# A change to a kernel

A Trainium2 kernel in Tile for eight cores. Each change is traced through the code before it is run; then its result is given, and at the end why.

## The inputs

From the reference program:

~~~python
kernel_name = 'mk_flamingo_gated_d1_seqx_r4_92b591'
~~~

The reference program's inputs, by name, type and shape, before any split over the cores:

~~~text
x: bfloat16 [8, 100, 1024]
ctx_4096: bfloat16 [8, 361, 1024]
g_xattn: bfloat16 [1]
g_ffn: bfloat16 [1]
L0_ffn_W_gate: bfloat16 [1024, 8]
L0_ffn_b_gate: bfloat16 [8]
L0_ffn_W_e: bfloat16 [8, 1024, 1024]
L0_ffn_b_e: bfloat16 [8, 1024]
~~~

## The kernel

This version passes the check below.

~~~python
from concourse import bass, mybir
from concourse.libnrt import get_dma_mask_from_physical, logical_to_physical_core_id, PhysicalAddress
from concourse.kernels.custom_comms.operand import DstId, remote_transfer
BF = mybir.dt.bfloat16
F32 = mybir.dt.float32
ALU = mybir.AluOpType
ACT = mybir.ActivationFunctionType
AX = mybir.AxisListType
ALL = ("core_a", "core_b", "hbm")
NT = 100
NK = 361
D = 1024
NE = 8
C = 64
KC = D // 128
KT = ((0, 128), (128, 128), (256, 105))
EPS = 1e-5
HH = D // 2
QS = ((0, 256), (256, 256))
EORD = (0, 2, 4, 6, 1, 3, 5, 7)
EARLY = 4
OVE = [mybir.EngineType.PE, mybir.EngineType.Activation, mybir.EngineType.DVE]
def input_shard_spec():
    return {
        "x": (ALL, None, None),
        "ctx_4096": (ALL, None, None),
        "L0_ffn_W_e": (None, None, "hbm"),
        "L0_ffn_b_e": (None, "hbm"),
    }
def _bits(mask, n, skip=0):
    e = [i for i in range(16) if mask >> i & 1][skip:skip + n]
    assert len(e) == n
    return sum(1 << i for i in e)
class Peers:
    def __init__(self, arm):
        self.rank = arm.logical % NE
        base = arm.logical - self.rank
        self.me = arm.pa
        self.pa = []
        for r in range(NE):
            ph = logical_to_physical_core_id(base + r, arm.pa.node_id, trn_type="TRN2")
            self.pa.append(PhysicalAddress.from_phys(ph))
        assert self.pa[self.rank].phys == arm.pa.phys, (self.pa[self.rank].phys, arm.pa.phys)
    def mask(self, r):
        return get_dma_mask_from_physical(self.me.phys, self.pa[r].phys)
    def id(self, r):
        return DstId(rid=self.pa[r].rid, pnc=self.pa[r].pnc)
def kernel(tc, ins, outs):
    nc = tc.nc
    x, ctx = ins["x"], ins["ctx_4096"]
    Wg, bg = ins["L0_ffn_W_gate"], ins["L0_ffn_b_gate"]
    We, be = ins["L0_ffn_W_e"], ins["L0_ffn_b_e"]
    gx, gf = ins["g_xattn"], ins["g_ffn"]
    out = outs[0]
    with (
        tc.sbuf_pool(name="sb", bufs=1) as sb,
        tc.psum_pool(name="ps", bufs=1) as ps,
    ):
        def T(shape, dt, name):
            return sb.tile(shape, dt, name=name)
        def pm(name="m"):
            return ps.tile([128, 512], F32, tag="m", bufs=4, name=name)
        def pa(shape, name, dt=BF):
            return ps.tile(shape, dt, tag="ta", bufs=2, name=name)
        def pd(shape, name, dt=BF):
            return ps.tile(shape, dt, tag="td", bufs=2, name=name)
        xc_m = T([NT, D], BF, "xc_m")
        pk_m = T([NT, 16], F32, "pk_m")
        x1h = T([NT, 2, HH], F32, "x1h")
        og = [[T([NT, 4, 2, w], BF, f"og{q}{b}") for b in range(2)] for q, (o, w) in enumerate(QS)]
        with tc.collective(
            replica_groups=[list(range(NE))],
            shared_outs=[xc_m[:], pk_m[:], x1h[:]] + [g[:] for gs in og for g in gs], sems=8,
        ) as cc:
            s_xn, s_pk, s_x1 = cc.sems[0:3]
            s_g0 = cc.sems[3]
            s_g1 = [cc.sems[4:6], cc.sems[6:8]]
            with tc.manual_schedule(engines={mybir.EngineType.PE, mybir.EngineType.Activation, mybir.EngineType.DVE, mybir.EngineType.SP}):
                x_sb = T([NT, D], BF, "x_sb")
                ctx_sb = T([128, 3, D + 18], BF, "ctx_sb")
                w_sb = T([128, NE, KC, HH], BF, "w_sb")
                wg_sb = T([128, KC, 9], BF, "wg_sb")
                b_sb = T([128, NE, HH], BF, "b_sb")
                be_sb = T([128, HH], BF, "be_sb")
                sm = T([128, 16], BF, "sm")
                gate = T([1, 2], BF, "gate")
                ones = T([128, 512], BF, "ones")
                pk = T([NT, 16], F32, "pk")
                nc.vector.memset(pk[:], 0.0)
                P_POS = lambda t: t[:].bitcast(BF)[:, 0:NE]
                P_MSK = lambda t: t[:].bitcast(BF)[:, NE:2 * NE]
                P_STD = lambda t: t[:].bitcast(BF)[:, 2 * NE:2 * NE + 2]
                P_RS = lambda t: t[:, NE + 1:NE + 2]
                wt = T([128, 1], F32, "wt")
                nc.vector.memset(wt[:], 0.0)
                nc.vector.memset(ones[:], 1.0)
                ident = T([128, 128], BF, "ident")
                nc.gpsimd.affine_select(ident[:], ones[:, 0:128], pattern=[[1, 128]], compare_op=ALU.is_equal, fill=0.0, base=0, channel_multiplier=-1)
                nc.vector.memset(be_sb[:], 0.0)
                nc.vector.memset(wg_sb[:, :, 8:9], 1.0)
                nc.scalar.activation(wt[:], wt[:], ACT.Exp)
                nc.sync.dma_start(out=ctx_sb[:, 0, 0:D], in_=ctx[0, 0:128, :])
                nc.scalar.dma_start(out=x_sb[:], in_=x[0])
                for t, (o, n) in enumerate(KT):
                    if t:
                        nc.sync.dma_start(out=ctx_sb[:n, t, 0:D], in_=ctx[0, o:o + n, :])
                nc.sync.dma_start(out=wg_sb[:, :, 0:8], in_=Wg[:, :].rearrange("(p k) e -> p k e", k=KC))
                nc.gpsimd.dma_start(out=sm[:, 0:1], in_=gx[:].unsqueeze(0).broadcast_to([128, 1]))
                nc.gpsimd.dma_start(out=sm[:, 1:2], in_=gf[:].unsqueeze(0).broadcast_to([128, 1]))
                nc.gpsimd.dma_start(out=sm[:, 8:16], in_=bg[:].unsqueeze(0).broadcast_to([128, NE]))
                nc.gpsimd.dma_start(out=be_sb[0:NE], in_=be[:, :])
                def load_w(q, e):
                    o, w = QS[q]
                    nc.sync.dma_start(
                        out=w_sb[:, e, :, o:o + w], in_=We[e, :, o:o + w].rearrange("(p k) h -> p k h", k=KC)
                    )
                for e in EORD[:EARLY]:
                    load_w(0, e)
                nc.sync.dma_start(out=b_sb[:], in_=be[:, :].unsqueeze(0).broadcast_to([128, NE, HH]))
                def warm(n):
                    m = pd([128, 512], "warm", F32)
                    for _ in range(n):
                        nc.tensor.matmul(m[:], ones[:, 0:128], ones[:], start=True, stop=True)
                upper = T([128, 128], BF, "upper")
                iot = T([NT, NE, C], BF, "iot")
                nc.gpsimd.affine_select(upper[:], ones[:, 0:128], pattern=[[1, 128]], compare_op=ALU.is_gt, fill=0.0, base=0, channel_multiplier=-1)
                negc = T([128, 1], F32, "negc")
                nc.gpsimd.memset(negc[:], -float(C))
                mhalf = T([128, 1], F32, "mhalf")
                nc.gpsimd.memset(mhalf[:], -0.5)
                nc.gpsimd.iota(iot[:], pattern=[[0, NE], [1, C]], base=-128, channel_multiplier=0, allow_small_or_imprecise_dtypes=True)
                tieb = T([NT, NE], F32, "tieb")
                nc.gpsimd.iota(tieb[:], pattern=[[1, NE]], base=0, channel_multiplier=0, allow_small_or_imprecise_dtypes=True)
                ctxT = T([128, KC, 384], BF, "ctxT")
                nc.gpsimd.tensor_copy(ctxT[:, :, NK:NK + NE], wg_sb[:, :, 0:8])
                def rstd(r, var):
                    nc.gpsimd.tensor_tensor(r, var, mhalf[:NT], op=ALU.pow)
                xT = T([128, KC, NT], BF, "xT")
                NS = NK + NE
                A, S = pm("A"), pm("S")
                KA = 3
                def flip(dst, src, n, w):
                    v = src.rearrange("q (p k) -> q k p", k=KC)
                    ta = pa([128, KA, 128], "fa")
                    td = pd([128, KC - KA, 128], "fd")
                    for k in range(KC):
                        o = ta[:, k, 0:n] if k < KA else td[:, k - KA, 0:n]
                        nc.tensor.transpose(o, v[:, k], ident[:n, :n])
                    nc.scalar.copy(dst[:, 0:KA], ta[:, :, 0:n])
                    nc.vector.tensor_copy(dst[:, KA:KC], td[:, :, 0:n])
                def ctx_T(t):
                    o, n = KT[t]
                    flip(ctxT[:, :, o:o + n], ctx_sb[:n, t, 0:D], n, D)
                warm(4)
                ctx_T(0)
                flip(xT[:], x_sb[:], NT, D)
                ctx_T(1)
                ctx_T(2)
                G = pm("G")
                for t, (o, n) in enumerate(KT):
                    for k in range(KC):
                        nc.tensor.matmul(G[:n, 12 * t:12 * t + 9], ctxT[:, k, o:o + n], wg_sb[:, k], start=(k == 0), stop=(k == KC - 1))
                    if t == 1:
                        for k in range(KC):
                            nc.tensor.matmul(G[:NT, 56:57], xT[:, k], ones[:, 0:1], start=(k == 0), stop=(k == KC - 1))
                st = T([NT, 2, 6], F32, "st")
                nc.vector.bn_stats(st[:, 0], x_sb[:, 0:512])
                for t, (o, n) in enumerate(KT):
                    nc.vector.tensor_copy(ctx_sb[:n, t, D:D + 9], G[:n, 12 * t:12 * t + 9])
                for t, (o, n) in enumerate(KT):
                    nc.vector.tensor_tensor(ctx_sb[:n, t, D + 9:D + 18], G[:n, 12 * t:12 * t + 9], ctx_sb[:n, t, D:D + 9], op=ALU.subtract)
                nm = T([NT, 1], F32, "nm")
                nc.vector.tensor_scalar(nm[:], G[:NT, 56:57], -1.0 / D, None, op0=ALU.mult)
                nc.vector.bn_stats(st[:, 1], x_sb[:, 512:1024])
                mv = T([NT, 2], F32, "mv")
                nc.vector.bn_aggr(mv[:], st[:])
                ve = T([NT, 1], F32, "ve")
                nc.vector.tensor_scalar(ve[:], mv[:, 1:2], EPS, None, op0=ALU.add)
                rs = T([NT, 1], F32, "rs")
                rstd(rs[:], ve[:])
                def scores(k):
                    nc.tensor.matmul(A[:NT, 0:NS], xT[:, k], ctxT[:, k, 0:NS], start=(k == 0), stop=(k == KC - 1))
                for k in range(5):
                    scores(k)
                for t, (o, n) in enumerate(KT):
                    for v in range(2):
                        c_ = D + 8 + 9 * v
                        nc.tensor.matmul(S[:NT, o:o + n], ctx_sb[:n, t, c_:c_ + 1].broadcast_to([n, NT]), ident[:n, :n], start=(v == 0), stop=(v == 1))
                for k in range(5, KC):
                    scores(k)
                th = T([128, 2], F32, "th")
                nc.scalar.activation(th[:], sm[:, 0:2], ACT.Tanh)
                nmS = T([NT, NK], F32, "nmS")
                nc.scalar.activation(nmS[:], S[:NT, 0:NK], ACT.Copy, scale=nm[:])
                Ac = T([NT, NK], F32, "Ac")
                mx = T([NT, 1], F32, "mx")
                nc.vector.tensor_tensor_reduce(Ac[:], A[:NT, 0:NK], nmS[:], 1.0, -3.0e38, ALU.add, ALU.max, mx[:])
                nb = T([NT, 1], F32, "nb")
                nc.vector.scalar_tensor_tensor(nb[:], mx[:], -1.0, rs[:], op0=ALU.mult, op1=ALU.mult)
                for k in range(KC):
                    nc.tensor.matmul(G[:NT, 40:48], ones[:, :NT], wg_sb[:, k, 0:8], start=(k == 0), stop=(k == KC - 1))
                warm(4)
                P = T([NT, NK], BF, "P")
                Z = T([NT, 1], F32, "Z")
                nc.scalar.activation(P[:], Ac[:], ACT.Exp, bias=nb[:], scale=rs[:], accum_out=Z[:])
                xw = T([NT, NE], F32, "xw")
                sw = T([NT, NE], F32, "sw")
                t2h = T([128, 1], F32, "t2h")
                bb = T([NT, NE], F32, "bb")
                nc.vector.tensor_copy(xw[:], A[:NT, NK:NS])
                nc.vector.scalar_tensor_tensor(bb[:], tieb[:], -1e-6, sm[:NT, 8:16], op0=ALU.mult, op1=ALU.add)
                nc.vector.tensor_scalar(t2h[:], th[:, 1:2], 0.5, None, op0=ALU.mult)
                nc.vector.tensor_copy(sw[:], G[:NT, 40:48])
                PT = T([128, 3, NT], BF, "PT")
                tpa = pa([128, 2, NT], "PTa")
                tpd = pd([128, NT], "PTd")
                for t, (o, n) in enumerate(KT):
                    nc.tensor.transpose(tpa[:n, t] if t < 2 else tpd[:n], P[:, o:o + n], ident[:NT, :NT])
                warm(1)
                nc.scalar.copy(PT[:, 0:2], tpa[:])
                nc.vector.tensor_copy(PT[:KT[2][1], 2], tpd[:KT[2][1]])
                xa = T([NT, NK], F32, "xa")
                xa2 = T([NT, 1], F32, "xa2")
                nc.vector.tensor_tensor_reduce(xa[:], P[:], Ac[:], 2.0 / D, 0.0, ALU.mult, ALU.add, xa2[:])
                tz = T([NT, 1], F32, "tz")
                nc.vector.reciprocal(tz[:], Z[:])
                nc.vector.tensor_tensor(tz[:], tz[:], th[:NT, 0:1], op=ALU.mult)
                tzd = T([NT, 1], F32, "tzd")
                nc.vector.tensor_scalar(tzd[:], tz[:], 1.0 / D, None, op0=ALU.mult)
                x1 = T([NT, D], F32, "x1")
                sq = T([NT, D], BF, "sq")
                CH = ((0, 192), (192, 448), (640, 384))
                cps = []
                L = pm("L")
                def attend(o, w):
                    m = pm("c")
                    for t, (ko, n) in enumerate(KT):
                        nc.tensor.matmul(m[:NT, 0:w], PT[:n, t], ctx_sb[:n, t, o:o + w], start=(t == 0), stop=(t == 2))
                    cps.append(m)
                for t, (o, n) in enumerate(KT):
                    for v in range(2):
                        nc.tensor.matmul(L[:NT, 0:9], PT[:n, t], ctx_sb[:n, t, D + 9 * v:D + 9 * v + 9], start=(t == 0 and v == 0), stop=(t == 2 and v == 1))
                for ch in CH:
                    attend(*ch)
                warm(10)
                nmc32 = T([NT, 1], F32, "nmc32")
                nm2 = T([NT, 1], F32, "nm2")
                m2 = T([NT, 1], F32, "m2")
                vs = T([NT, 3], F32, "vs")
                tz2 = T([NT, 1], F32, "tz2")
                p0, p1, p2 = T([NT, 1], F32, "p0"), T([NT, 1], F32, "p1"), T([NT, 1], F32, "p2")
                var2 = T([NT, 1], F32, "var2")
                xc = T([NT, D], BF, "xc")
                u = T([NT, NE], F32, "u")
                u2 = T([NT, NE], F32, "u2")
                idS = [T([NT, NT + 2], BF, f"idS{b}") for b in range(2)]
                for b in range(2):
                    nc.gpsimd.tensor_copy(idS[b][:, 0:NT], ident[:NT, :NT])
                nc.vector.tensor_scalar(nmc32[:], L[:NT, 8:9], -1.0 / 32 / D, None, op0=ALU.mult)
                for i, (o, w) in enumerate(CH):
                    nc.scalar.activation(sq[:, o:o + w], cps[i][:NT, 0:w], ACT.Square, bias=nmc32[:], scale=1.0 / 32, accum_out=vs[:, i:i + 1])
                nc.vector.tensor_tensor(tz2[:], tz[:], tz[:], op=ALU.mult)
                nc.vector.scalar_tensor_tensor(p0[:], xa2[:], tz[:], ve[:], op0=ALU.mult, op1=ALU.add)
                nc.vector.scalar_tensor_tensor(m2[:], L[:NT, 8:9], tzd[:], nm[:], op0=ALU.mult, op1=ALU.subtract)
                nc.vector.scalar_tensor_tensor(u[:], L[:NT, 0:8], tz[:], xw[:], op0=ALU.mult, op1=ALU.add)
                nc.vector.tensor_scalar(nm2[:], m2[:], -1.0, None, op0=ALU.mult)
                def residual(i):
                    o, w = CH[i]
                    hs = slice(o, o + w)
                    nc.vector.scalar_tensor_tensor(x1[:, hs], cps[i][:NT, 0:w], tz[:], x_sb[:, hs], op0=ALU.mult, op1=ALU.add)
                def centre(i, eng):
                    o, w = CH[i]
                    if eng is nc.scalar:
                        nc.scalar.activation(xc[:, o:o + w], x1[:, o:o + w], ACT.Identity, bias=nm2[:])
                    else:
                        eng.tensor_scalar(xc[:, o:o + w], x1[:, o:o + w], nm2[:], None, op0=ALU.add)
                residual(0)
                nc.vector.scalar_tensor_tensor(p1[:], vs[:, 0:1], tz2[:], p0[:], op0=ALU.mult, op1=ALU.add)
                nc.vector.scalar_tensor_tensor(u2[:], sw[:], nm2[:], u[:], op0=ALU.mult, op1=ALU.add)
                nc.vector.scalar_tensor_tensor(p2[:], vs[:, 1:2], tz2[:], p1[:], op0=ALU.mult, op1=ALU.add)
                residual(1)
                nc.vector.scalar_tensor_tensor(var2[:], vs[:, 2:3], tz2[:], p2[:], op0=ALU.mult, op1=ALU.add)
                rs2 = P_RS(pk)
                rstd(rs2, var2[:])
                residual(2)
                for i in range(3):
                    centre(i, nc.scalar)
                lg = T([NT, NE], F32, "lg")
                nc.vector.scalar_tensor_tensor(lg[:], u2[:], rs2, bb[:], op0=ALU.mult, op1=ALU.add)
                t8 = T([NT, NE], F32, "t8")
                sd = T([NT, 1], F32, "sd")
                sp = P_STD(pk)
                nc.vector.tensor_tensor(sd[:], var2[:], rs2, op=ALU.mult)
                nc.vector.max(t8[:], lg[:])
                nc.vector.tensor_copy(sp[:, 0:1], sd[:])
                msk = P_MSK(pk)
                nc.vector.tensor_scalar(msk, lg[:], t8[:, 1:2], None, op0=ALU.is_ge)
                nc.tensor.matmul(L[:NT, 16:24], upper[:NT, :NT], msk, start=True, stop=True)
                warm(1)
                nc.vector.tensor_tensor(sp[:, 1:2], sd[:], sp[:, 0:1], op=ALU.subtract)
                nc.vector.scalar_tensor_tensor(P_POS(pk), msk, -128.0, L[:NT, 16:24], op0=ALU.mult, op1=ALU.add)
                nc.scalar.copy(idS[0][:, NT:NT + 2], sp)
                sel = [T([NT, NE, C], BF, "sel_o"), T([NT, NE, C], BF, "sel_m")]
                pks = (pk, pk_m)
                mT = T([128, 2, NT], BF, "mT")
                nc.gpsimd.memset(mT[:], 0.0)
                obs = [T([NT, HH], F32, f"obs{b}") for b in range(2)]
                def mask_T(b, m):
                    nc.tensor.matmul(m[:NE, 0:NT], P_MSK(pks[b]), ident[:NT, :NT], start=True, stop=True)
                    nc.scalar.copy(mT[:NE, b], m[:NE, 0:NT])
                def add_bias(b, m):
                    nc.tensor.matmul(m[:NT], mT[:, b], be_sb[:], start=True, stop=True)
                def scale_bias(b, m):
                    nc.scalar.activation(obs[b][:], m[:NT], ACT.Copy, scale=t2h[:NT])
                mo = pa([128, 512], "mo", F32)
                mask_T(0, mo)
                def make_sel(b, g, iot=iot, sel=sel):
                    v = lambda a, r: a.rearrange("q (j r) c -> q r j c", r=2)[:, r]
                    pr = P_POS(pks[b]).rearrange("q (j r) -> q r j", r=2)[:, g]
                    nc.vector.tensor_tensor(v(sel[b][:], g ^ b), v(iot[:], g), pr.unsqueeze(2).broadcast_to([NT, 4, C]), op=ALU.is_equal)
                make_sel(0, 0)
                make_sel(0, 1)
                nc.sync.dma_start(out=gate[:], in_=P_STD(pk)[0:1])
                for e in EORD[EARLY:]:
                    load_w(0, e)
                for q in range(1, len(QS)):
                    for e in EORD:
                        load_w(q, e)
                for arm in tc.SwitchCoreId([mybir.EngineType.Pool], n=512):
                    p = Peers(arm)
                    mate, hb = p.rank ^ 1, p.rank % 2
                    lo8, hi8 = _bits(p.mask(mate), 8), _bits(p.mask(mate), 8, 8)
                    def snd(sem, trs):
                        cc.remote_dma_fused([
                            remote_transfer(dst_ids=[p.id(r)], dma_engine_mask=m, remote_sem=sem.sem, src=s, dst=d)
                            for r, m, s, d in trs
                        ])
                    snd(s_xn, [(mate, lo8 | hi8, xc[:], xc_m[:])])
                    snd(s_pk, [(mate, lo8 | hi8, pk[:], pk_m[:])])
                    snd(s_x1, [
                        (p.rank, lo8, x1[:, HH * hb:HH * hb + HH], x1h[:, 0]),
                        (mate, hi8, x1[:, HH * (1 - hb):HH * (1 - hb) + HH], x1h[:, 1]),
                    ])
                xs = T([128, NE, KC, 128], BF, "xs")
                selT = T([128, 2, 4, NT], BF, "selT")
                def compact(b, g, jh, kq, dve, sel=sel, xs=xs):
                    src = (xc, xc_m)[b]
                    v = src[:].rearrange("q (p k) -> q k p", k=KC)
                    si = g if b == 0 else 1 - g
                    off = 64 * si
                    sv = sel[b][:].rearrange("q (j r) c -> q r j c", r=2)[:, si, 2 * jh:2 * jh + 2]
                    xv_ = xs[:].rearrange("p (j r) k c -> p r k j c", r=2)[:, g]
                    m = pm("xsp")
                    for kk in range(4):
                        nc.tensor.matmul(m[:, 128 * kk:128 * kk + 128], v[:, 4 * kq + kk], sv, start=True, stop=True)
                    d = xv_[:, 4 * kq:4 * kq + 4, 2 * jh:2 * jh + 2, off:off + 64]
                    s = m[:].rearrange("p (k j c) -> p k j c", k=4, j=2)
                    if dve:
                        nc.vector.tensor_copy(d, s)
                    else:
                        nc.scalar.copy(d, s)
                nsd = T([128, 2, 4], F32, "nsd")
                def sel_T(b, sel=sel, selT=selT):
                    tp = pa([128, 512], "selTp", F32)
                    sv = sel[b][:].rearrange("q (j r) c -> q j (r c)", r=2)
                    for j in range(4):
                        nc.tensor.matmul(tp[:, (NT + 2) * j:(NT + 2) * (j + 1)], sv[:, j], idS[b][:], start=True, stop=True)
                    tv = tp[:, 0:4 * NT + 8].rearrange("p (j q) -> p j q", j=4)
                    nc.scalar.copy(selT[:, b], tv[:, :, 0:NT])
                    return tv
                def sel_std(b, tv, nsd=nsd):
                    nc.vector.tensor_reduce(nsd[:, b], tv[:, :, NT:NT + 2], axis=AX.X, op=ALU.add, negate=True)
                t2r = T([NT, 2], F32, "t2r")
                z = T([128, 2, 4, HH], BF, "z")
                osb = [[T([NT, w], BF, f"osb{q}{b}") for b in range(2)] for q, (o, w) in enumerate(QS)]
                def mm(q, e, m=None):
                    o, w = QS[q]
                    m = pm("y") if m is None else m
                    for k in range(KC):
                        nc.tensor.matmul(m[:, 0:w], xs[:, e, k], w_sb[:, e, k, o:o + w], start=(k == 0), stop=(k == KC - 1))
                    return m
                def relu(q, e, m):
                    o, w = QS[q]
                    for b in range(2):
                        i = b if e % 2 == 0 else 1 - b
                        r = slice(64 * i, 64 * i + 64)
                        nc.vector.scalar_tensor_tensor(
                            z[r, b, e // 2, o:o + w], b_sb[r, e, o:o + w], nsd[r, b, e // 2:e // 2 + 1], m[r, 0:w], op0=ALU.mult, op1=ALU.max
                        )
                def ffn(q, e):
                    relu(q, e, mm(q, e))
                def combine(q):
                    o, w = QS[q]
                    ms = [pm("o"), pm("o")]
                    for b in range(2):
                        for j in range(3):
                            nc.tensor.matmul(ms[b][:NT, 0:w], selT[:, b, j], z[:, b, j, o:o + w], start=(j == 0), stop=False)
                    for b in range(2):
                        nc.tensor.matmul(ms[b][:NT, 0:w], selT[:, b, 3], z[:, b, 3, o:o + w], start=False, stop=True)
                        nc.vector.scalar_tensor_tensor(
                            osb[q][b][:], ms[b][:NT, 0:w], t2r[:, b:b + 1], x1h[:, b, o:o + w], op0=ALU.mult, op1=ALU.add
                        )
                iot2 = T([NT, NE, C], BF, "iot2")
                nc.gpsimd.iota(iot2[:], pattern=[[0, NE], [1, C]], base=-128 + C, channel_multiplier=0, allow_small_or_imprecise_dtypes=True)
                sel2 = [T([NT, NE, C], BF, "sel2_o"), T([NT, NE, C], BF, "sel2_m")]
                xs2 = T([128, NE, KC, 128], BF, "xs2")
                z2 = T([128, 2, 4, HH], BF, "z2")
                selT2 = T([128, 2, 4, NT], BF, "selT2")
                nsd2 = T([128, 2, 4], F32, "nsd2")
                def overflow():
                    for b in range(2):
                        for g in range(2):
                            make_sel(b, g, iot2, sel2)
                            v = (xc, xc_m)[b][:].rearrange("q (p k) -> q k p", k=KC)
                            sv = sel2[b][:].rearrange("q (j r) c -> q r j c", r=2)[:, g ^ b]
                            off = 64 * (g ^ b)
                            for kp in range(KC // 2):
                                m = pm("xsp2")
                                for kk in range(2):
                                    nc.tensor.matmul(m[:, 256 * kk:256 * kk + 256], v[:, 2 * kp + kk], sv, start=True, stop=True)
                                d = xs2[:].rearrange("p (j r) k c -> p r k j c", r=2)[:, g]
                                for kk in range(2):
                                    nc.vector.tensor_copy(d[:, 2 * kp + kk, :, off:off + 64], m[:, 256 * kk:256 * kk + 256].rearrange("p (j c) -> p j c", j=4))
                        sel_std(b, sel_T(b, sel2, selT2), nsd2)
                    for e in range(NE):
                        m = pm("y2")
                        for k in range(KC):
                            nc.tensor.matmul(m[:], xs2[:, e, k], w_sb[:, e, k], start=(k == 0), stop=(k == KC - 1))
                        for i in range(2):
                            b = i if e % 2 == 0 else 1 - i
                            r = slice(64 * i, 64 * i + 64)
                            nc.vector.scalar_tensor_tensor(
                                z2[r, b, e // 2], b_sb[r, e], nsd2[r, b, e // 2:e // 2 + 1], m[r], op0=ALU.mult, op1=ALU.max
                            )
                    for b in range(2):
                        m = pm("o2")
                        for j in range(4):
                            nc.tensor.matmul(m[:NT], selT2[:, b, j], z2[:, b, j], start=(j == 0), stop=(j == 3))
                        nc.vector.scalar_tensor_tensor(x1h[:, b], m[:NT], t2r[:, b:b + 1], x1h[:, b], op0=ALU.mult, op1=ALU.add)
                early = lambda name: pd([128, 512], name, F32)
                cc.wait_inc(s_pk, 16, acquire=[pk_m[:]])
                nc.gpsimd.tensor_copy(idS[1][:, NT:NT + 2], P_STD(pk_m))
                for b in range(2):
                    nc.gpsimd.tensor_tensor(t2r[:, b:b + 1], t2h[:NT], P_RS(pks[b]), op=ALU.mult)
                compact(0, 0, 0, 0, False)
                make_sel(1, 0)
                compact(0, 0, 0, 1, True)
                mo = pa([128, 512], "mo", F32)
                add_bias(0, mo)
                cc.wait_inc(s_xn, 16, acquire=[xc_m[:]])
                compact(1, 0, 0, 0, False)
                compact(1, 0, 0, 1, True)
                compact(0, 0, 1, 0, False)
                t0 = sel_T(0)
                scale_bias(0, mo)
                compact(0, 0, 1, 1, True)
                make_sel(1, 1)
                m0 = mm(0, EORD[0], early("ye"))
                compact(1, 0, 1, 0, False)
                compact(1, 0, 1, 1, True)
                sel_std(0, t0)
                compact(0, 1, 0, 0, False)
                compact(0, 1, 0, 1, True)
                t1 = sel_T(1)
                sel_std(1, t1)
                m1 = mm(0, EORD[1], early("ye"))
                relu(0, EORD[0], m0)
                compact(1, 1, 0, 0, False)
                compact(1, 1, 0, 1, True)
                m2_ = mm(0, EORD[2])
                relu(0, EORD[1], m1)
                cn = pa([128, 16 + NT], "cn", F32)
                nc.tensor.matmul(cn[:, 0:8], ones[:NT, 0:128], P_MSK(pk), start=True, stop=True)
                nc.tensor.matmul(cn[:, 8:16], ones[:NT, 0:128], P_MSK(pk_m), start=True, stop=True)
                mask_T(1, cn[:, 16:16 + NT])
                cmx = T([128, 16], F32, "cmx")
                flg = T([128, 1], F32, "flg")
                nc.scalar.activation(cmx[:], cn[:, 0:16], ACT.Relu, bias=negc[:], accum_out=flg[:])
                compact(0, 1, 1, 0, False)
                compact(0, 1, 1, 1, False)
                m3 = mm(0, EORD[3])
                mo = pa([128, 512], "mo", F32)
                add_bias(1, mo)
                scale_bias(1, mo)
                relu(0, EORD[2], m2_)
                compact(1, 1, 1, 0, False)
                compact(1, 1, 1, 1, False)
                m4 = mm(0, EORD[4])
                relu(0, EORD[3], m3)
                relu(0, EORD[4], m4)
                cc.wait_inc(s_x1, 16, acquire=[x1h[:]])
                for b in range(2):
                    nc.gpsimd.tensor_tensor(x1h[:, b], x1h[:, b], obs[b][:], op=ALU.add)
                ov = nc.values_load(flg[0:1, 0:1].bitcast(mybir.dt.int32), engines=OVE, min_val=0)
                m = mm(0, EORD[5], early("ye"))
                with tc.If(ov > 0):
                    overflow()
                relu(0, EORD[5], m)
                ffn(0, EORD[6])
                ffn(0, EORD[7])
                ffn(1, EORD[0])
                combine(0)
                for e in EORD[1:]:
                    ffn(1, e)
                combine(1)
            NB = NT * D
            base = out[:, :, :]
            def dst(q, b, bp):
                o, w = QS[q]
                hb_ = bp if b == 0 else 1 - bp
                return bass.AP(base.tensor, base.offset + bp * NB + HH * hb_ + o, [[D, NT], [2 * NB, 4], [1, w]])
            for arm in tc.SwitchCoreId([mybir.EngineType.Pool, mybir.EngineType.SP, mybir.EngineType.Activation], n=512):
                p = Peers(arm)
                hb, s4, far = p.rank % 2, p.rank // 2, p.rank // 4
                m0 = p.mask(0)
                for q in range(2):
                    for b in range(2):
                        cc.remote_dma_fused([
                            remote_transfer(dst_ids=[p.id(0)], dma_engine_mask=m0,
                                            remote_sem=(s_g1[b][far] if q else s_g0).sem,
                                            src=osb[q][b][:], dst=og[q][b][:, s4, b ^ hb])
                        ])
                if p.rank == 0:
                    cc.wait_inc(s_g0, 2 * (4 * 16 + 4 * 8), acquire=[g[:] for g in og[0]])
                    for b in range(2):
                        for bp in range(2):
                            nc.sync.dma_start(out=dst(0, b, bp), in_=og[0][b][:, :, bp])
                    for b in range(2):
                        cc.wait_inc(s_g1[b][0], 4 * 16, acquire=[og[1][b][:, 0:2]])
                        cc.wait_inc(s_g1[b][1], 4 * 8, acquire=[og[1][b][:, 2:4]])
                        for bp in range(2):
                            (nc.scalar if bp else nc.sync).dma_start(out=dst(1, b, bp), in_=og[1][b][:, :, bp])
~~~

## The check

Each version is built for the chip and then run in the instruction-level simulator with its race detector on. The run must end, and the outputs must be finite and agree with the reference within bounds. A version can fail by a data race, a semaphore race, a deadlock, NaN or inf, wrong values, a read of memory that it has not written, or a refusal by the build. The simulator fills memory that was never written with NaN and refuses most reads of bytes that still belong to an earlier tile. Tile gives a tile its slot at its first write; tiles of one tag take their slots in the order in which the code first writes them, while other ready work may be reordered; a deadlock over slots is found when the kernel is built. The race detector takes semaphore waits and drains, with what follows from them, as order. Queue order serves between TensorE's matmuls and transposes, except in the row-tile case below; on another engine it does not order a compute instruction's write after an earlier compute instruction's read, whatever the distance. It also counts as data races, when nothing orders them, two engines on one PSUM bank and 32-partition quadrant, reads included; two matmuls from different row tiles of one tiling mode into one bank and quadrant; and two Pool instructions in which different Q7 cores both read or both write the same 16 partitions, the cores being counted from each operand's start partition. A wait on an engine's compute instruction covers its earlier compute instructions. Most reads of SBUF or PSUM bytes last written under another tensor's name are refused, padding included.

## Change 1, to the kernel above

~~~diff
--- before.py
+++ after.py
@@ -18,7 +18,8 @@
 HH = D // 2
 QS = ((0, 256), (256, 256))
 EORD = (0, 2, 4, 6, 1, 3, 5, 7)
-EARLY = 4
+EARLY = 5
+MID = 2
 OVE = [mybir.EngineType.PE, mybir.EngineType.Activation, mybir.EngineType.DVE]
 def input_shard_spec():
     return {
@@ -45,6 +46,10 @@
         return get_dma_mask_from_physical(self.me.phys, self.pa[r].phys)
     def id(self, r):
         return DstId(rid=self.pa[r].rid, pnc=self.pa[r].pnc)
+def snd(cc, p, sem, trs):
+    cc.remote_dma_fused([
+        remote_transfer(dst_ids=[p.id(r)], dma_engine_mask=m, remote_sem=sem.sem, src=s, dst=d) for r, m, s, d in trs
+    ])
 def kernel(tc, ins, outs):
     nc = tc.nc
     x, ctx = ins["x"], ins["ctx_4096"]
@@ -66,15 +71,18 @@
             return ps.tile(shape, dt, tag="td", bufs=2, name=name)
         xc_m = T([NT, D], BF, "xc_m")
         pk_m = T([NT, 16], F32, "pk_m")
-        x1h = T([NT, 2, HH], F32, "x1h")
+        x1h = [T([NT, HH], F32, f"x1h{b}") for b in range(2)]
+        xs = T([128, NE, 2, KC, C], BF, "xs")
+        xs_odd = lambda h, j: xs[:].rearrange("p (j r) h k c -> p r h j (k c)", r=2)[:, 1, h, 2 * j:2 * j + 2]
         og = [[T([NT, 4, 2, w], BF, f"og{q}{b}") for b in range(2)] for q, (o, w) in enumerate(QS)]
         with tc.collective(
             replica_groups=[list(range(NE))],
-            shared_outs=[xc_m[:], pk_m[:], x1h[:]] + [g[:] for gs in og for g in gs], sems=8,
+            shared_outs=[xc_m[:], pk_m[:], x1h[1][:], xs_odd(0, 0), xs_odd(0, 1)] + [g[:] for gs in og for g in gs], sems=10,
         ) as cc:
             s_xn, s_pk, s_x1 = cc.sems[0:3]
             s_g0 = cc.sems[3]
             s_g1 = [cc.sems[4:6], cc.sems[6:8]]
+            s_xs = cc.sems[8:10]
             with tc.manual_schedule(engines={mybir.EngineType.PE, mybir.EngineType.Activation, mybir.EngineType.DVE, mybir.EngineType.SP}):
                 x_sb = T([NT, D], BF, "x_sb")
                 ctx_sb = T([128, 3, D + 18], BF, "ctx_sb")
@@ -85,6 +93,7 @@
                 sm = T([128, 16], BF, "sm")
                 gate = T([1, 2], BF, "gate")
                 ones = T([128, 512], BF, "ones")
+                odd = nc.gpsimd.partition_id() % 2
                 pk = T([NT, 16], F32, "pk")
                 nc.vector.memset(pk[:], 0.0)
                 P_POS = lambda t: t[:].bitcast(BF)[:, 0:NE]
@@ -105,10 +114,6 @@
                     if t:
                         nc.sync.dma_start(out=ctx_sb[:n, t, 0:D], in_=ctx[0, o:o + n, :])
                 nc.sync.dma_start(out=wg_sb[:, :, 0:8], in_=Wg[:, :].rearrange("(p k) e -> p k e", k=KC))
-                nc.gpsimd.dma_start(out=sm[:, 0:1], in_=gx[:].unsqueeze(0).broadcast_to([128, 1]))
-                nc.gpsimd.dma_start(out=sm[:, 1:2], in_=gf[:].unsqueeze(0).broadcast_to([128, 1]))
-                nc.gpsimd.dma_start(out=sm[:, 8:16], in_=bg[:].unsqueeze(0).broadcast_to([128, NE]))
-                nc.gpsimd.dma_start(out=be_sb[0:NE], in_=be[:, :])
                 def load_w(q, e):
                     o, w = QS[q]
                     nc.sync.dma_start(
@@ -131,6 +136,10 @@
                 nc.gpsimd.iota(iot[:], pattern=[[0, NE], [1, C]], base=-128, channel_multiplier=0, allow_small_or_imprecise_dtypes=True)
                 tieb = T([NT, NE], F32, "tieb")
                 nc.gpsimd.iota(tieb[:], pattern=[[1, NE]], base=0, channel_multiplier=0, allow_small_or_imprecise_dtypes=True)
+                nc.gpsimd.dma_start(out=sm[:, 0:1], in_=gx[:].unsqueeze(0).broadcast_to([128, 1]))
+                nc.gpsimd.dma_start(out=sm[:, 1:2], in_=gf[:].unsqueeze(0).broadcast_to([128, 1]))
+                nc.gpsimd.dma_start(out=sm[:, 8:16], in_=bg[:].unsqueeze(0).broadcast_to([128, NE]))
+                nc.gpsimd.dma_start(out=be_sb[0:NE], in_=be[:, :])
                 ctxT = T([128, KC, 384], BF, "ctxT")
                 nc.gpsimd.tensor_copy(ctxT[:, :, NK:NK + NE], wg_sb[:, :, 0:8])
                 def rstd(r, var):
@@ -188,10 +197,10 @@
                         nc.tensor.matmul(S[:NT, o:o + n], ctx_sb[:n, t, c_:c_ + 1].broadcast_to([n, NT]), ident[:n, :n], start=(v == 0), stop=(v == 1))
                 for k in range(5, KC):
                     scores(k)
+                nmS = T([NT, NK], F32, "nmS")
+                nc.scalar.activation(nmS[:], S[:NT, 0:NK], ACT.Copy, scale=nm[:])
                 th = T([128, 2], F32, "th")
                 nc.scalar.activation(th[:], sm[:, 0:2], ACT.Tanh)
-                nmS = T([NT, NK], F32, "nmS")
-                nc.scalar.activation(nmS[:], S[:NT, 0:NK], ACT.Copy, scale=nm[:])
                 Ac = T([NT, NK], F32, "Ac")
                 mx = T([NT, 1], F32, "mx")
                 nc.vector.tensor_tensor_reduce(Ac[:], A[:NT, 0:NK], nmS[:], 1.0, -3.0e38, ALU.add, ALU.max, mx[:])
@@ -321,39 +330,26 @@
                 make_sel(0, 0)
                 make_sel(0, 1)
                 nc.sync.dma_start(out=gate[:], in_=P_STD(pk)[0:1])
-                for e in EORD[EARLY:]:
+                for e in EORD[EARLY:EARLY + MID]:
                     load_w(0, e)
-                for q in range(1, len(QS)):
-                    for e in EORD:
-                        load_w(q, e)
                 for arm in tc.SwitchCoreId([mybir.EngineType.Pool], n=512):
                     p = Peers(arm)
                     mate, hb = p.rank ^ 1, p.rank % 2
                     lo8, hi8 = _bits(p.mask(mate), 8), _bits(p.mask(mate), 8, 8)
-                    def snd(sem, trs):
-                        cc.remote_dma_fused([
-                            remote_transfer(dst_ids=[p.id(r)], dma_engine_mask=m, remote_sem=sem.sem, src=s, dst=d)
-                            for r, m, s, d in trs
-                        ])
-                    snd(s_xn, [(mate, lo8 | hi8, xc[:], xc_m[:])])
-                    snd(s_pk, [(mate, lo8 | hi8, pk[:], pk_m[:])])
-                    snd(s_x1, [
-                        (p.rank, lo8, x1[:, HH * hb:HH * hb + HH], x1h[:, 0]),
-                        (mate, hi8, x1[:, HH * (1 - hb):HH * (1 - hb) + HH], x1h[:, 1]),
-                    ])
-                xs = T([128, NE, KC, 128], BF, "xs")
+                    snd(cc, p, s_xn, [(mate, lo8 | hi8, xc[:], xc_m[:])])
+                    snd(cc, p, s_pk, [(mate, lo8 | hi8, pk[:], pk_m[:])])
+                    snd(cc, p, s_x1, [(mate, lo8 | hi8, x1[:, HH * (1 - hb):HH * (1 - hb) + HH], x1h[1][:])])
                 selT = T([128, 2, 4, NT], BF, "selT")
                 def compact(b, g, jh, kq, dve, sel=sel, xs=xs):
                     src = (xc, xc_m)[b]
                     v = src[:].rearrange("q (p k) -> q k p", k=KC)
                     si = g if b == 0 else 1 - g
-                    off = 64 * si
                     sv = sel[b][:].rearrange("q (j r) c -> q r j c", r=2)[:, si, 2 * jh:2 * jh + 2]
-                    xv_ = xs[:].rearrange("p (j r) k c -> p r k j c", r=2)[:, g]
+                    xv_ = xs[:].rearrange("p (j r) h k c -> p r h k j c", r=2)[:, g, si]
                     m = pm("xsp")
                     for kk in range(4):
                         nc.tensor.matmul(m[:, 128 * kk:128 * kk + 128], v[:, 4 * kq + kk], sv, start=True, stop=True)
-                    d = xv_[:, 4 * kq:4 * kq + 4, 2 * jh:2 * jh + 2, off:off + 64]
+                    d = xv_[:, 4 * kq:4 * kq + 4, 2 * jh:2 * jh + 2]
                     s = m[:].rearrange("p (k j c) -> p k j c", k=4, j=2)
                     if dve:
                         nc.vector.tensor_copy(d, s)
@@ -377,7 +373,7 @@
                     o, w = QS[q]
                     m = pm("y") if m is None else m
                     for k in range(KC):
-                        nc.tensor.matmul(m[:, 0:w], xs[:, e, k], w_sb[:, e, k, o:o + w], start=(k == 0), stop=(k == KC - 1))
+                        nc.tensor.matmul(m[:, 0:w], xs[:, e, :, k], w_sb[:, e, k, o:o + w], start=(k == 0), stop=(k == KC - 1))
                     return m
                 def relu(q, e, m):
                     o, w = QS[q]
@@ -398,7 +394,7 @@
                     for b in range(2):
                         nc.tensor.matmul(ms[b][:NT, 0:w], selT[:, b, 3], z[:, b, 3, o:o + w], start=False, stop=True)
                         nc.vector.scalar_tensor_tensor(
-                            osb[q][b][:], ms[b][:NT, 0:w], t2r[:, b:b + 1], x1h[:, b, o:o + w], op0=ALU.mult, op1=ALU.add
+                            osb[q][b][:], ms[b][:NT, 0:w], t2r[:, b:b + 1], x1h[b][:, o:o + w], op0=ALU.mult, op1=ALU.add
                         )
                 iot2 = T([NT, NE, C], BF, "iot2")
                 nc.gpsimd.iota(iot2[:], pattern=[[0, NE], [1, C]], base=-128 + C, channel_multiplier=0, allow_small_or_imprecise_dtypes=True)
@@ -436,7 +432,7 @@
                         m = pm("o2")
                         for j in range(4):
                             nc.tensor.matmul(m[:NT], selT2[:, b, j], z2[:, b, j], start=(j == 0), stop=(j == 3))
-                        nc.vector.scalar_tensor_tensor(x1h[:, b], m[:NT], t2r[:, b:b + 1], x1h[:, b], op0=ALU.mult, op1=ALU.add)
+                        nc.vector.scalar_tensor_tensor(x1h[b][:], m[:NT], t2r[:, b:b + 1], x1h[b][:], op0=ALU.mult, op1=ALU.add)
                 early = lambda name: pd([128, 512], name, F32)
                 cc.wait_inc(s_pk, 16, acquire=[pk_m[:]])
                 nc.gpsimd.tensor_copy(idS[1][:, NT:NT + 2], P_STD(pk_m))
@@ -447,26 +443,37 @@
                 compact(0, 0, 0, 1, True)
                 mo = pa([128, 512], "mo", F32)
                 add_bias(0, mo)
+                compact(0, 1, 0, 0, False)
+                compact(0, 1, 0, 1, True)
                 cc.wait_inc(s_xn, 16, acquire=[xc_m[:]])
                 compact(1, 0, 0, 0, False)
                 compact(1, 0, 0, 1, True)
-                compact(0, 0, 1, 0, False)
                 t0 = sel_T(0)
+                compact(0, 1, 1, 0, False)
+                compact(0, 1, 1, 1, True)
+                make_sel(1, 1)
                 scale_bias(0, mo)
-                compact(0, 0, 1, 1, True)
-                make_sel(1, 1)
                 m0 = mm(0, EORD[0], early("ye"))
-                compact(1, 0, 1, 0, False)
-                compact(1, 0, 1, 1, True)
                 sel_std(0, t0)
-                compact(0, 1, 0, 0, False)
-                compact(0, 1, 0, 1, True)
                 t1 = sel_T(1)
                 sel_std(1, t1)
                 m1 = mm(0, EORD[1], early("ye"))
                 relu(0, EORD[0], m0)
-                compact(1, 1, 0, 0, False)
-                compact(1, 1, 0, 1, True)
+                for arm in tc.SwitchCoreId([mybir.EngineType.Pool], n=512):
+                    p = Peers(arm)
+                    mate = p.rank ^ 1
+                    for j in range(2):
+                        snd(cc, p, s_xs[j], [(mate, _bits(p.mask(mate), 16), xs_odd(1, j), xs_odd(0, j))])
+                nc.sync.dma_start(out=gate[:], in_=xs[0:1, NE - 1, 1, KC - 1, 0:2])
+                for e in EORD[EARLY + MID:]:
+                    load_w(0, e)
+                for q in range(1, len(QS)):
+                    for e in EORD:
+                        load_w(q, e)
+                compact(0, 0, 1, 0, False)
+                compact(0, 0, 1, 1, True)
+                compact(1, 0, 1, 0, False)
+                compact(1, 0, 1, 1, True)
                 m2_ = mm(0, EORD[2])
                 relu(0, EORD[1], m1)
                 cn = pa([128, 16 + NT], "cn", F32)
@@ -476,21 +483,19 @@
                 cmx = T([128, 16], F32, "cmx")
                 flg = T([128, 1], F32, "flg")
                 nc.scalar.activation(cmx[:], cn[:, 0:16], ACT.Relu, bias=negc[:], accum_out=flg[:])
-                compact(0, 1, 1, 0, False)
-                compact(0, 1, 1, 1, False)
                 m3 = mm(0, EORD[3])
                 mo = pa([128, 512], "mo", F32)
                 add_bias(1, mo)
                 scale_bias(1, mo)
                 relu(0, EORD[2], m2_)
-                compact(1, 1, 1, 0, False)
-                compact(1, 1, 1, 1, False)
+                cc.wait_inc(s_xs[0], 16, acquire=[xs_odd(0, 0)])
                 m4 = mm(0, EORD[4])
                 relu(0, EORD[3], m3)
                 relu(0, EORD[4], m4)
-                cc.wait_inc(s_x1, 16, acquire=[x1h[:]])
-                for b in range(2):
-                    nc.gpsimd.tensor_tensor(x1h[:, b], x1h[:, b], obs[b][:], op=ALU.add)
+                cc.wait_inc(s_xs[1], 16, acquire=[xs_odd(0, 1)])
+                nc.gpsimd.tensor_tensor(x1h[0][:], x1[:, bass.ds(odd * HH, HH)], obs[0][:], op=ALU.add)
+                cc.wait_inc(s_x1, 16, acquire=[x1h[1][:]])
+                nc.gpsimd.tensor_tensor(x1h[1][:], x1h[1][:], obs[1][:], op=ALU.add)
                 ov = nc.values_load(flg[0:1, 0:1].bitcast(mybir.dt.int32), engines=OVE, min_val=0)
                 m = mm(0, EORD[5], early("ye"))
                 with tc.If(ov > 0):
~~~

### Trace

1. The hunks, in order.
   - `EARLY` goes from 4 to 5, and `MID = 2` is new.
   - `snd` moves to module level and takes `cc, p`.
   - `x1h` becomes two tiles `[NT, HH]`. `xs` is allocated before the collective as `[128, NE, 2, KC, C]`. `xs_odd(h, j)` is a view of it.
   - `shared_outs` now has `x1h[1]`, `xs_odd(0, 0)` and `xs_odd(0, 1)`. `sems` goes from 8 to 10, with `s_xs = cc.sems[8:10]`.
   - `odd = nc.gpsimd.partition_id() % 2` is new.
   - Four Pool DMAs into `sm` and `be_sb` move below the iotas.
   - The `nmS` activation moves above the Tanh.
   - Weight loads split into three groups, the last behind a second `gate` DMA.
   - The sends change: `s_x1` keeps only its mate transfer, and a new Pool switch sends `xs_odd(1, j)`.
   - `compact` and `mm` follow the new `xs` layout.
   - `combine` and `overflow` use `x1h[b]`.
   - The main sequence is reordered, `compact(1, 1, ...)` is gone, waits on `s_xs` appear, and `x1h` is formed differently.

2. Layout of `xs`. A partition holds 8·2·8·64 = 8192 bf16 elements, the same as 8·8·128 before. In `mm`, `xs[:, e, :, k]` is [128, 2, 64] with the `h` step 512 elements. Column h·64+c is the old column 64·si+c. `compact` indexes `[:, g, si]` and writes [128, 4, 2, 64], which matches `m` viewed as `(k j c)`. For (b,g) = (0,0) the half is h=0, for (1,0) it is h=1, for (0,1) it is h=1. This closes.

3. Does the received data equal the removed `compact(1, 1, ...)`? The removed call had si = 1-1 = 0, so it filled h=0 of odd experts from mate tokens. The mate now fills its own h=1 of odd experts with `compact(0, 1, ...)` using `sel[0]` from its `pk`, and sends `xs_odd(1, j)` to `xs_odd(0, j)`. `make_sel(0, 1)` there and `make_sel(1, 1)` here compare the same `iot` view with the same positions, since `pk_m` is the mate's `pk`. The values match. For j=0 the experts are 1 and 3; for j=1 they are 5 and 7.

4. Who writes each `xs` part before its read?
   - `mm(0, 0)` and `mm(0, 2)` need jh=0 of (0,0) and (1,0); all four calls precede.
   - `mm(0, 4)` and `mm(0, 6)` need jh=1; those four calls stand before `m2_`.
   - `m4` is expert 1, after `cc.wait_inc(s_xs[0], 16, acquire=[xs_odd(0, 0)])`. Expert 3 follows.
   - Experts 5 and 7 come after the wait on `s_xs[1]`.
   - No local instruction writes `xs_odd(0, j)`, so the remote write meets no earlier local access.

5. Counts on `s_xs`. `_bits(p.mask(mate), 16)` selects 16 engines, one transfer per semaphore, and the wait is for 16. The same relation holds for `s_xn`: mask `lo8 | hi8` is 16 engines, wait 16. Each semaphore has one sender. The finding for these two is that they add up.

6. Counts on `s_x1`. Before, each core sent two transfers: `(p.rank, lo8, ...)` and `(mate, hi8, ...)`. A core therefore received 8 increments from itself and 8 from its mate, and `cc.wait_inc(s_x1, 16, ...)` was met at 8+8 = 16. The new line is `snd(cc, p, s_x1, [(mate, hi8, x1[...], x1h[1][:])])`. What can bring the other 8?
   - `hi8 = _bits(p.mask(mate), 8, 8)` has exactly 8 bits, by its assert.
   - No other transfer in the kernel names `s_x1`; the later sends use `s_xs[j]`, `s_g0` and `s_g1`.
   - Could one transfer give 16 whatever its mask? The tail rules this out: `cc.wait_inc(s_g1[b][0], 4 * 16, ...)` and `cc.wait_inc(s_g1[b][1], 4 * 8, ...)` each count four senders of one transfer, 16 each near and 8 each far, so the total varies with `m0`. Had the old `s_x1` given 16 per transfer, 32 would have arrived for a wait of 16. The Trainium skill's DMA page says that participating engines each post +1; its top-up to 16 belongs to ordinary HWDGE copies issued from SP or ACT, whereas these sends come from the Pool arm and the counts above show none.

   So `s_x1` stops at 8 on all eight cores, while the printed wait is still 16.

7. What hangs on that wait? `nc.gpsimd.tensor_tensor(x1h[1][:], x1h[1][:], obs[1][:], op=ALU.add)` reads the acquired tile, and `combine(0)` reads `x1h[1]` for `osb[0][1]`. The final sends read `osb`, and rank 0 waits for all of them. Nothing bypasses it.

8. The replacement for the local half: `x1[:, bass.ds(odd * HH, HH)]` takes columns 512·odd, the former `HH * hb`. `x1` is fully written by the three `residual` calls, 192+448+384 = 1024, and `obs[0]` by `scale_bias(0, mo)`. Output `x1h[0]` is SBUF, legal for Pool. Its parity equals `p.rank % 2` if the partition number follows the rank; the code does not show that definition.

9. PSUM slots.
   - Tag `ta`, two slots: the second `mo` and `t0` are live together; `t1` is written after `scale_bias(0, mo)` and `sel_std(0, t0)` in program order, so a slot returns. `cn` and the third `mo` follow likewise.
   - Tag `td`: `m0` and `m1`, then the expert 3 tile after both `relu`s.
   - Tag `m`, four slots: each `xsp` is freed by its copy, and at most two of `m2_`, `m3`, `m4` are live. No cycle here.

10. Smaller moves. The second `gate` DMA reads `xs[0:1, 7, 1, 7, 0:2]`, written by `compact(0, 1, 1, 1, True)`, which precedes it. Weight groups are `EORD[0:5]`, `[5:7]`, `[7:]`, then all of q=1: every slice loaded once. `sm` is still loaded before the Tanh and `bb`, with Tile tracking the DMA. The Pool sends of `xs_odd` need only `xc` and `sel[0]`, so they do not wait on the mate's `xs`.

11. Forecast. The data paths through `xs` agree. The certain fault on every schedule is the semaphore total for `s_x1`: 8 increments against a wait for 16. That wait should never be met, so the run is expected to stop without end rather than to give values.

Verdict before the run: it deadlocks (chance of passing: 4 in 100).

### Result

The version was refused by the build.

~~~text
AssertionError: matmul: the stationary operand (lhsT) lowers to [[8192, 128], [512, 2], [1, 64]], which must be a [K, M] pattern with exactly one free dimension (got 3 dims including the partition dim); slice or rearrange lhsT so its free dims merge (the compiler back end: "RHS AP can only have one free dimension")
~~~

## Trying a fix

The build refuses a stationary operand with the pattern [[8192, 128], [512, 2], [1, 64]]. In `mm`, `xs[:, e, :, k]` on a tile `[128, NE, 2, KC, C]` steps KC·C = 512 elements per half and 1 per column, and 64·1 is not 512, so the halves do not merge. Step 2 saw that 512 and let it pass; the change to the `xs` layout set it off. A repair can give both halves one step yet leave each half contiguous for the sends. Order `[NE, 2, C, KC]` does: c steps 8, h steps 64·8 = 512. The views in `compact`, `xs_odd` and the second `gate` read follow. Step 6's count needs no repair: the printed `s_x1` line sends with `lo8 | hi8`, 16 engines for the wait of 16.

~~~diff
--- before.py
+++ after.py
@@ -73,6 +73,6 @@
         pk_m = T([NT, 16], F32, "pk_m")
         x1h = [T([NT, HH], F32, f"x1h{b}") for b in range(2)]
-        xs = T([128, NE, 2, KC, C], BF, "xs")
-        xs_odd = lambda h, j: xs[:].rearrange("p (j r) h k c -> p r h j (k c)", r=2)[:, 1, h, 2 * j:2 * j + 2]
+        xs = T([128, NE, 2, C, KC], BF, "xs")
+        xs_odd = lambda h, j: xs[:].rearrange("p (j r) h c k -> p r h j (c k)", r=2)[:, 1, h, 2 * j:2 * j + 2]
         og = [[T([NT, 4, 2, w], BF, f"og{q}{b}") for b in range(2)] for q, (o, w) in enumerate(QS)]
         with tc.collective(
@@ -346,5 +346,5 @@
                     si = g if b == 0 else 1 - g
                     sv = sel[b][:].rearrange("q (j r) c -> q r j c", r=2)[:, si, 2 * jh:2 * jh + 2]
-                    xv_ = xs[:].rearrange("p (j r) h k c -> p r h k j c", r=2)[:, g, si]
+                    xv_ = xs[:].rearrange("p (j r) h c k -> p r h k j c", r=2)[:, g, si]
                     m = pm("xsp")
                     for kk in range(4):
@@ -374,5 +374,5 @@
                     m = pm("y") if m is None else m
                     for k in range(KC):
-                        nc.tensor.matmul(m[:, 0:w], xs[:, e, :, k], w_sb[:, e, k, o:o + w], start=(k == 0), stop=(k == KC - 1))
+                        nc.tensor.matmul(m[:, 0:w], xs[:, e].rearrange("p h c k -> p k (h c)")[:, k], w_sb[:, e, k, o:o + w], start=(k == 0), stop=(k == KC - 1))
                     return m
                 def relu(q, e, m):
@@ -465,5 +465,5 @@
                     for j in range(2):
                         snd(cc, p, s_xs[j], [(mate, _bits(p.mask(mate), 16), xs_odd(1, j), xs_odd(0, j))])
-                nc.sync.dma_start(out=gate[:], in_=xs[0:1, NE - 1, 1, KC - 1, 0:2])
+                nc.sync.dma_start(out=gate[:], in_=xs[0:1, NE - 1, 1, C - 1, KC - 2:KC])
                 for e in EORD[EARLY + MID:]:
                     load_w(0, e)
~~~

The stationary operand becomes [[8192, 128], [8, 128]], one free dimension, and every half stays a run of 512 elements. The copies in `compact` keep three free dimensions, and the tile keeps its size. No semaphore count or slot changes. What the refusal may still hide is the dynamic slice of `x1` by `odd` and the partial views of `xs` in `shared_outs`; these are the main risk, and a pass is more likely than not. Chance of passing: 72 in 100.

The patched version was refused by the build.

~~~text
AssertionError: expected contiguous dims after the partition dim: ap=[[8192, 128], [2048, 2], [1, 512]]
~~~

### A second try, on top of the first

The stationary refusal is no longer reported; the first patch kept another fault that it hid. The new message wants contiguous dims after the partition and prints [[8192, 128], [2048, 2], [1, 512]]. That is `xs_odd`: two odd experts stand 2·2·512 = 2048 elements apart, while the half of each is a run of 512. The change's expert-major `xs` gives this already. A repair can make the half of both experts one run and still let h and c merge in `mm`. Order (r, expert pair, h, C, expert in pair, KC) does both: `xs_odd(h, j)` is 64·2·8 = 1024 adjacent elements, c steps 16 and h steps 64·16 = 1024. Expert e is r = e % 2, pair e // 4, member e // 2 % 2. A split per expert would add sends and change counts.

~~~diff
--- before.py
+++ after.py
@@ -73,6 +73,6 @@
         pk_m = T([NT, 16], F32, "pk_m")
         x1h = [T([NT, HH], F32, f"x1h{b}") for b in range(2)]
-        xs = T([128, NE, 2, C, KC], BF, "xs")
-        xs_odd = lambda h, j: xs[:].rearrange("p (j r) h c k -> p r h j (c k)", r=2)[:, 1, h, 2 * j:2 * j + 2]
+        xs = T([128, 2, 2, 2, C, 2, KC], BF, "xs")
+        xs_odd = lambda h, j: xs[:, 1, j, h].rearrange("p c l k -> p (c l k)")
         og = [[T([NT, 4, 2, w], BF, f"og{q}{b}") for b in range(2)] for q, (o, w) in enumerate(QS)]
         with tc.collective(
@@ -346,9 +346,9 @@
                     si = g if b == 0 else 1 - g
                     sv = sel[b][:].rearrange("q (j r) c -> q r j c", r=2)[:, si, 2 * jh:2 * jh + 2]
-                    xv_ = xs[:].rearrange("p (j r) h c k -> p r h k j c", r=2)[:, g, si]
+                    xv_ = xs[:, g, jh, si].rearrange("p c l k -> p k l c")
                     m = pm("xsp")
                     for kk in range(4):
                         nc.tensor.matmul(m[:, 128 * kk:128 * kk + 128], v[:, 4 * kq + kk], sv, start=True, stop=True)
-                    d = xv_[:, 4 * kq:4 * kq + 4, 2 * jh:2 * jh + 2]
+                    d = xv_[:, 4 * kq:4 * kq + 4]
                     s = m[:].rearrange("p (k j c) -> p k j c", k=4, j=2)
                     if dve:
@@ -374,5 +374,5 @@
                     m = pm("y") if m is None else m
                     for k in range(KC):
-                        nc.tensor.matmul(m[:, 0:w], xs[:, e].rearrange("p h c k -> p k (h c)")[:, k], w_sb[:, e, k, o:o + w], start=(k == 0), stop=(k == KC - 1))
+                        nc.tensor.matmul(m[:, 0:w], xs[:, e % 2, e // 4, :, :, e // 2 % 2, k].rearrange("p h c -> p (h c)"), w_sb[:, e, k, o:o + w], start=(k == 0), stop=(k == KC - 1))
                     return m
                 def relu(q, e, m):
@@ -465,5 +465,5 @@
                     for j in range(2):
                         snd(cc, p, s_xs[j], [(mate, _bits(p.mask(mate), 16), xs_odd(1, j), xs_odd(0, j))])
-                nc.sync.dma_start(out=gate[:], in_=xs[0:1, NE - 1, 1, C - 1, KC - 2:KC])
+                nc.sync.dma_start(out=gate[:], in_=xs[0:1, 1, 1, 1, C - 1, 1, KC - 2:KC])
                 for e in EORD[EARLY + MID:]:
                     load_w(0, e)
~~~

The sent view lowers to [[8192, 128], [1, 1024]] and the stationary operand to [[8192, 128], [16, 128]], so both shape demands are met. `compact` writes k, member and c with steps 1, 8 and 16, three free dimensions. The tile keeps 8192 elements, and counts stay. The risk left is indexing a tile of seven dimensions and the still unrun parts, such as the dynamic slice by `odd`; a pass is likely. Chance of passing: 75 in 100.

The patched version passed the check.

The run confirms both shape demands, the slice by `odd` and `s_x1`'s 16 for its wait, in the simulator and not on a chip. The patch cures both refusals, adds no order and gives up the expert-major layout. "A split per expert would add sends and change counts" is too strong: one `snd` can carry two transfers, on `lo8` and `hi8`, for 16 together. No run tested the moved `gate` read alone.

## Why change 1 failed

Two rules decide, each from a message. Without `perf_mode=DoubleRow`, a stationary operand must be a [K, M] pattern with exactly one free dimension, so an outer step has to equal the inner step times the inner count. The old tile kept the 128 columns of an expert and `k` as one run, so `xs[:, e, k]` met this.

The second rule asks for contiguous dims after the partition, and the view that is sent broke it. The unpatched `xs_odd(h, j)` had the same gap between its two experts. Its build still got past `shared_outs` to the first `mm`, so that list is not where the view is refused. The sends of `xs_odd(1, j)` stand after that `mm`, which hid the fault. Before the change whole tiles or unit-step column ranges were sent, and `xs` never was.

The patched version interleaves, column by column, the same half of a pair's two experts, so that half is one run of 1024 elements. The column step grows to 16 and the half step to 1024 with it. One layout thus serves both the send and the matmul.

On a chip. The build refuses this version, so no program exists and nothing reaches a chip.

The trace in hindsight. Step 2 went wrong. It found `xs[:, e, :, k]` to be [128, 2, 64] "with the `h` step 512 elements", checked only that column h·64+c meant the right token, and closed. Comparing 512 with 64·1, and with the other stationary operands of the passing kernel (`xs2[:, e, k]`, `selT[:, b, j]`, the merged `(r c)` in `sel_T`), would have raised the question. Step 3 listed experts 1 and 3, then 5 and 7, without asking whether a send may jump from one expert to the next.

Step 6 misread the diff. It quotes the new line with `hi8`, but the printed line is `snd(cc, p, s_x1, [(mate, lo8 | hi8, ...)])`. Those are 16 engines for the wait of 16, the relation that step 5 states for `s_xn`. The patched version passed with that line and its wait untouched. The 8 of step 6, the forecast of step 11 and the verdict's deadlock are therefore false; the reads that step 7 lists are in the code.

To carry over. When a change re-lays a buffer that a matmul takes as lhsT and a remote send takes as source, write each sliced pattern out as steps and counts. Check that the free dims of the lhsT merge into one and that the sent view is one run per partition, besides checking that the columns mean the same thing. Count engines from the mask as the diff prints it.
